# A change to a kernel

A Trainium2 kernel in raw Bass for eight cores. Each change is traced through the code before it is run; then its result is given, and at the end why.

## The inputs

From the reference program:

~~~python
kernel_name = 'mk_xattn_seq_d4_seqx_r4_e0c585'
~~~

The reference program's inputs, by name, type and shape, before any split over the cores:

~~~text
x: float32 [8, 256, 256]
ctx_1024: float32 [8, 256, 256]
mask_Bx1x1xS2_if1: int32 [8, 1, 1, 256]
mask_Bx1xSxS2_if1: int32 [8, 1, 256, 256]
L0_xattn_sa_wq: float32 [256, 256]
L0_xattn_sa_bq: float32 [256]
L0_xattn_sa_wk: float32 [256, 256]
L0_xattn_sa_bk: float32 [256]
L0_xattn_sa_wv: float32 [256, 256]
L0_xattn_sa_bv: float32 [256]
L0_xattn_sa_wo: float32 [256, 256]
L0_xattn_sa_bo: float32 [256]
L0_xattn_ca_wq: float32 [256, 256]
L0_xattn_ca_bq: float32 [256]
L0_xattn_ca_wk: float32 [256, 256]
L0_xattn_ca_bk: float32 [256]
L0_xattn_ca_wv: float32 [256, 256]
L0_xattn_ca_bv: float32 [256]
L0_xattn_ca_wo: float32 [256, 256]
L0_xattn_ca_bo: float32 [256]
L0_xattn_ffn_w1: float32 [1024, 256]
L0_xattn_ffn_b1: float32 [1024]
L0_xattn_ffn_w2: float32 [256, 1024]
L0_xattn_ffn_b2: float32 [256]
L0_xattn_ln1_g: float32 [256]
L0_xattn_ln1_b: float32 [256]
L0_xattn_ln2_g: float32 [256]
L0_xattn_ln2_b: float32 [256]
L0_xattn_ln3_g: float32 [256]
L0_xattn_ln3_b: float32 [256]
L1_xattn_e_wq: float32 [256, 256]
L1_xattn_e_wk: float32 [256, 256]
L1_xattn_e_wv: float32 [256, 256]
L1_xattn_e_wm: float32 [256, 256]
L1_xattn_e_w1: float32 [256, 512]
L1_xattn_e_w2: float32 [512, 256]
L1_xattn_e_g1: float32 [256]
L1_xattn_e_b1: float32 [256]
L1_xattn_e_g2: float32 [256]
L1_xattn_e_b2: float32 [256]
L1_xattn_d_wq0: float32 [256, 256]
L1_xattn_d_wk0: float32 [256, 256]
L1_xattn_d_wv0: float32 [256, 256]
L1_xattn_d_wm0: float32 [256, 256]
L1_xattn_d_wq1: float32 [256, 256]
L1_xattn_d_wk1: float32 [256, 256]
L1_xattn_d_wv1: float32 [256, 256]
L1_xattn_d_wm1: float32 [256, 256]
L1_xattn_d_w1: float32 [256, 512]
L1_xattn_d_w2: float32 [512, 256]
L1_xattn_d_g0: float32 [256]
L1_xattn_d_b0: float32 [256]
L1_xattn_d_g1: float32 [256]
L1_xattn_d_b1: float32 [256]
L1_xattn_d_g2: float32 [256]
L1_xattn_d_b2: float32 [256]
L2_xattn_sa_ln_g: float32 [256]
L2_xattn_sa_ln_b: float32 [256]
L2_xattn_sa_in_w: float32 [768, 256]
L2_xattn_sa_in_b: float32 [768]
L2_xattn_sa_out_w: float32 [256, 256]
L2_xattn_sa_out_b: float32 [256]
L2_xattn_ca_q_ln_g: float32 [256]
L2_xattn_ca_q_ln_b: float32 [256]
L2_xattn_ca_kv_ln_g: float32 [256]
L2_xattn_ca_kv_ln_b: float32 [256]
L2_xattn_ca_in_w: float32 [768, 256]
L2_xattn_ca_in_b: float32 [768]
L2_xattn_ca_out_w: float32 [256, 256]
L2_xattn_ca_out_b: float32 [256]
L2_xattn_moe_ln_g: float32 [256]
L2_xattn_moe_ln_b: float32 [256]
L2_xattn_router_w: float32 [8, 256]
L2_xattn_router_b: float32 [8]
L2_xattn_e_fc1_w: float32 [8, 1024, 256]
L2_xattn_e_fc1_b: float32 [8, 1024]
L2_xattn_e_fc2_w: float32 [8, 256, 1024]
L2_xattn_e_fc2_b: float32 [8, 256]
L3_xattn_mmha_wq: float32 [256, 256]
L3_xattn_mmha_wq_b: float32 [256]
L3_xattn_mmha_wk: float32 [256, 256]
L3_xattn_mmha_wk_b: float32 [256]
L3_xattn_mmha_wv: float32 [256, 256]
L3_xattn_mmha_wv_b: float32 [256]
L3_xattn_mmha_wo: float32 [256, 256]
L3_xattn_mmha_wo_b: float32 [256]
L3_xattn_mha_wq: float32 [256, 256]
L3_xattn_mha_wq_b: float32 [256]
L3_xattn_mha_wk: float32 [256, 256]
L3_xattn_mha_wk_b: float32 [256]
L3_xattn_mha_wv: float32 [256, 256]
L3_xattn_mha_wv_b: float32 [256]
L3_xattn_mha_wo: float32 [256, 256]
L3_xattn_mha_wo_b: float32 [256]
L3_xattn_ln1_g: float32 [256]
L3_xattn_ln1_b: float32 [256]
L3_xattn_ln2_g: float32 [256]
L3_xattn_ln2_b: float32 [256]
L3_xattn_ln3_g: float32 [256]
L3_xattn_ln3_b: float32 [256]
L3_xattn_ffn_w1: float32 [256, 1024]
L3_xattn_ffn_b1: float32 [1024]
L3_xattn_ffn_w2: float32 [1024, 256]
L3_xattn_ffn_b2: float32 [256]
~~~

## The kernel

This version passes the check below. Parts that the changes do not touch are left out, as marked.

~~~python
from contextlib import ExitStack
import numpy as np
import concourse.bass as bass
from concourse import mybir
F32 = mybir.dt.float32
F32R = mybir.dt.float32r
BF16 = mybir.dt.bfloat16
I32 = mybir.dt.int32
U32 = mybir.dt.uint32
ALU = mybir.AluOpType
ACT = mybir.ActivationFunctionType
AX = mybir.AxisListType
P = 128
B = 8
S = 256
D = 256
NT = S // P
NF = D // P
H = 16
DH = D // H
# ... lines 21 to 57 left out
ROW_SLOTS = 3
# ... lines 59 to 93 left out
        self.sem, self.base = sem, base
    def at(self, k):
        return self.sem, self.base + k
class Core:
    def __init__(self, nc, ctx, d):
        self.nc, self.ctx, self.d = nc, ctx, d
        sb = lambda n, s, t=F32: ctx.enter_context(nc.sbuf_tensor(n, s, t))
# ... lines 101 to 105 left out
        self.X = sb("X", [P, NT, D])
        self.C = sb("C", [P, NT, D])
        self.xn = sb("xn", [P, NT, D])
        self.ctx_in = sb("ctx_in", [P, NT, D])
        self.xb = sb("xb", [P, NT, D])
        self.y = sb("y", [P, NT, D])
        self.z = sb("z", [P, NT, D])
        self.xT = sb("xT", [P, NF, S])
        self.ctxT = sb("ctxT", [P, NF, S])
        self.ctxnT = sb("ctxnT", [P, NF, S])
        self.cT = sb("cT", [P, NF, S])
        self.ring, self.ring_lo = zip(*[two_kinds(f"w{i}", [P, UNIT]) for i in range(RING)])
        self.hi = [sb(f"w_hi{i}", [P, UNIT], F32R) for i in range(HI_SLOTS)]
        self.rows = [sb(f"rows{i}", [P, MAXROWS, D]) for i in range(ROW_SLOTS)]
        self.cols = sb("cols", [P, NCOLS])
        self.sel = sb("sel", [P, 4, G, P], F32R)
        self.ident = self.cols[:, COFF["ident"]:COFF["ident"] + P]
        self.ident_heads = self.ident.rearrange("p (g i x) -> p g i x", g=G, i=2)
        self.ident_bf = sb("ident_bf", [P, P], BF16)
        self.still = self.ident_bf[:, :].unsqueeze(1).broadcast_to([P, 2 * S // P, P])
        self.eps = sb("eps", [P, 1])
        self.exps, self.big = two_kinds("exps_sb", [P, 4 * UNIT])
        tile = lambda i: self.big[:, i * UNIT:(i + 1) * UNIT]
        self.qx = tile(0).rearrange("p (f g s) -> p f g s", f=NF, g=G)
        self.kx = [x.rearrange("p (f g s) -> p f g s", f=NF, g=G) for x in (tile(1), sb("kx_odd", [P, UNIT], F32R)[:, :])]
        self.e = [self.exps[:, (2 + i) * UNIT:(3 + i) * UNIT].rearrange("p (k g s) -> p k g s", k=NT, g=G) for i in range(2)]
        self.tile = lambda i: tile(i).rearrange("p (f s) -> p f s", s=S)
        self.hid_hi = [self.tile(1 - i) for i in range(2)]
        self.hid_lo = [self.tile(2 + i) for i in range(2)]
        self.hid_l0 = self.exps[:, 2 * UNIT:3 * UNIT].rearrange("p (f s) -> p f s", s=S)
        self.hid = sb("hid", [P, FE // P, S])
        self.qh = sb("qh", [P, NF, S], F32R)
        self.ql = sb("ql", [P, NF, S], F32R)
        self.kh = sb("kh", [P, NF, S], F32R)
        self.kl = sb("kl", [P, NF, S], F32R)
        self.xh, self.xl = self.qh, self.ql
        self.vx = sb("vx", [P, NT, NF * G, 2, 2 * DH])
        self.pv_sb = sb("pv_sb", [P, NF, 2, S])
        self.picked = sb("picked", [P, NF, S])
        self.neg = [sb(f"neg{i}", [P, NT, G]) for i in range(2)]
        self.negb = [sb(f"negb{i}", [P, NT, G, 3], BF16) for i in range(2)]
        self.rcp = sb("rcp", [P, NF, S])
        self.rcp_sums = sb("rcp_sums", [P, NF, NT, 2 * G])
# ... lines 149 to 155 stand in the diff
        self.stats = sb("stats", [P, NT, 6])
        self.mv = sb("mv", [P, NT, 2])
        self.lnv = sb("lnv", [P, NT])
        self.rstd = sb("rstd", [P, NT])
        self.ctx_stats = sb("ctx_stats", [P, NT, 6])
        self.ctx_mv = sb("ctx_mv", [P, NT, 2])
        self.ctx_lnv = sb("ctx_lnv", [P, NT])
        self.ctx_rstd = sb("ctx_rstd", [P, NT])
        self.psum = ctx.enter_context(nc.psum_tensor("psum", [P, 8, 512], F32))
        self.unit_in = [self.mark(f"unit_in{i}", 0) for i in range(RING)]
        self.unit_done = {}
    def mark(self, name, k):
        if name not in self.sems:
            self.sems[name] = self.ctx.enter_context(self.nc.semaphore(name))
            self.counts[name] = 0
        m = Mark(self.sems[name], self.counts[name])
        self.counts[name] += k
        return m
    def keep_warm(self, pe, n, bank):
        for _ in range(n):
            pe.matmul(self.psum[:, bank, :], self.ident_bf[:, :], self.still,
                      start=True, stop=True)
    def other_half(self, i):
        h = slice(HALF * (1 - i), HALF * (2 - i))
        return self.kx[i][h, :, :, :].rearrange("p f g s -> p (f g s)").bitcast(F32)
    def place(self, which, row):
        return self.sel[:, which, :, :].rearrange("p g (i n) -> p g i n", i=2)[:, :, :, row:row + DH]
    def bank(self, i, a=2):
        return self.psum[:, i, :].rearrange("p (a n) -> p a n", a=a)
    def half(self, i):
        return self.psum[:, i, 0:S]
    def col(self, name, j=0):
        c = COFF[name] + j
        return self.cols[:, c:c + 1]
    def unit(self, name):
        return self.ring[UINDEX[name] % RING]
    def unit_ready(self, name):
        i = UINDEX[name]
        return self.unit_in[i % RING].sem, 16 * (i // RING + 1)
    def row(self, layer, j):
# ... lines 196 to 199 left out
class Turn:
    BANKS = 0, 2
    def __init__(self, c, src, ready, out, ln=None, by_tile=True, takes=1):
        self.c, self.src, self.ready, self.out, self.ln = c, src, ready, out, ln
# ... lines 204 to 207 left out
    def tensor(self, pe):
# ... lines 209 to 212 left out
        for t in range(NT):
            pe.wait_ge(ready, last - self.behind[t])
            for f in range(NF):
                m = pe.transpose(c.psum[:, self.BANKS[f], t * P:(t + 1) * P], self.src[:, t, f * P:(f + 1) * P], c.ident)
# ... lines 217 to 237 left out
class SplitTurn(Turn):
    def __init__(self, c, src, ready, ln=None):
        super().__init__(c, src, ready, c.xT, ln, takes=1 if ln else 0)
# ... lines 241 to 272 left out
class Rstd:
# ... lines 274 to 279 left out
    def stats_of(self, v, t, src):
        v.bn_stats(self.c.stats[:, t, :], src).then_inc(self.stats.sem, 1)
# ... lines 282 to 291 left out
class Norm:
    def __init__(self, c, src, ready):
        self.c, self.src, self.from_ = c, src, ready
# ... lines 295 to 299 left out
    def find(self, v):
        v.wait_ge(*self.from_)
        for t in range(NT):
            self.r.stats_of(v, t, self.src[:, t, :])
        self.r.mean_var(v)
    def apply(self, v):
        c = self.c
        v.wait_ge(*self.r.rstd.at(1))
        for t in range(NT):
            v.tensor_scalar(c.xn[:, t, :], self.src[:, t, :], c.mv[:, t, 0:1], c.rstd[:, t:t + 1],
# ... lines 310 to 313 left out
class Finish:
# ... lines 315 to 324 left out
    def gpsimd(self, pool):
        c = self.c
        row = self.bias if self.kind != "inner" else self.g + 1
# ... lines 328 to 330 left out
        pool.tensor_tensor(c.xb[:, :, :], self.state[:, :, :],
                           c.row(self.layer, row).unsqueeze(1).broadcast_to([P, NT, D]), ALU.add
                           ).then_inc(self.xb.sem, 1)
    def vector(self, v):
# ... lines 335 to 342 left out
        src = out
        if self.kind == "post":
            src = [c.y[:, t, :] for t in range(NT)]
        for t in range(NT):
            v.wait_ge(*self.out_psum.at(t + 1))
            if self.kind == "post":
                v.tensor_tensor(src[t], out[t], c.xb[:, t, :], ALU.add).then_inc(self.yd.sem, 1)
                v.wait_ge(*self.yd.at(t + 1))
            self.r.stats_of(v, t, src[t])
        self.r.mean_var(v)
        v.wait_ge(*self.r.mv.at(NT))
        for t in range(NT):
            v.scalar_tensor_tensor(c.z[:, t, :], src[t], c.mv[:, t, 0:1], c.row(self.layer, self.g),
# ... lines 356 to 358 left out
        for t in range(NT):
            last = c.row(self.layer, self.g + 1) if self.kind == "post" else c.xb[:, t, :]
# ... lines 361 to 376 left out
class Attention:
    Q_BANK, K_BANK = (3, 0), (4, 5)
    ROW_BANKS, GUARD_BANK, COLUMN_BANK, PV_BANK = (0, 1, 2), 3, 4, 6
    LAST_BANK = 1
    BLOCKS = 2 * NF
    HALVES = 2
    UNITS = HALVES * NT
    def __init__(self, c, name, state_ready, bq, bk, kind, g, mask=None, ln=None, kvT=None, kv_ready=None, by_tile=True):
        self.c, self.name, self.bq, self.bk, self.mask = c, name, bq, bk, mask
        self.cross = kvT is not None
        self.SEL_K = (6, 7), ((4, 5) if self.cross else (6, 7))
        self.SEL_Q = (2, 3), ((6, 7) if self.cross else (4, 5))
        self.V_BANK = 1 if self.cross else self.PV_BANK + 1
        self.norm = Norm(c, c.X, state_ready) if ln else None
        self.turn = Turn(c, c.xn if ln else c.X, self.norm.ready if ln else state_ready, c.xT, ln, by_tile)
        self.kvT, self.kv_ready = kvT if self.cross else c.xT, kv_ready
        n = self.BLOCKS
        mk = c.mark
        self.q_psum, self.k_psum, self.v_psum = mk("q_psum", NF), mk("k_psum", NF), mk("v_psum", 1)
        self.q_hi, self.q_lo, self.k_hi, self.k_lo = mk("q_hi", NF), mk("q_lo", NF), mk("k_hi", NF), mk("k_lo", NF)
        self.q_sel, self.k_sel = mk("q_stacked", NF * G // 2), mk("k_stacked", NF * G // 2)
        self.qx_a, self.qx_v = mk("qx_act", NF), mk("qx_dve", 1)
        self.kx_a, self.kx_v = mk("kx_act", 3 if self.cross else 4), mk("kx_dve", 1)
        self.kx_at = {(0, 0): (1, 0), (0, 1): (0, 1), (1, 0): (2, 1), (1, 1): (3, 1)} if self.cross else \
                     {(0, 0): (1, 1), (0, 1): (2, 1), (1, 0): (3, 1), (1, 1): (4, 1)}
        self.vx = mk("values", 2)
        self.scores, self.maxed = mk("scores", self.UNITS * n), mk("maxed", self.UNITS * n)
        self.neg_hi, self.neg_lo = mk("neg_hi", n), mk("neg_lo", n)
        self.neg_rows, self.guards = mk("neg_rows", n), mk("guards", n)
        self.keyed, self.exps = mk("keyed_scores", self.UNITS * n), mk("exps", self.UNITS * n)
        self.pv, self.weighted, self.sums_psum = mk("pv", n), mk("weighted", 1), mk("sums_psum", NF)
        self.weighted_even = mk("weighted_even", 1)
        self.weighted_odd = mk("weighted_odd", 1)
        self.picked = mk("picked", 1 + NF)
        self.rcp, self.on = mk("reciprocal", NF), mk("normalised", NF)
        self.rcp_spread, self.rcp_psum = mk("reciprocal_spread", NF), mk("reciprocal_psum", NF)
        self.fin = Finish(c, kind, name, c.X, state_ready, 1, g)
        self.ready = self.fin.ready
        c.unit_done[name] = self.fin.out_psum.at(NT)
        self.fill = None
        self.start = None
# ... lines 418 to 424 stand in the diff
        if self.fill:
            next(self.fill[engine])
    def k_proj(self, pe, f):
        project_features(self.c, pe, self.c.half(self.K_BANK[f]), self.c.unit(self.name), NF * D, D, f, self.kvT
                         ).then_inc(self.k_psum.sem, 1)
    def q_proj(self, pe, f):
        project_features(self.c, pe, self.c.half(self.Q_BANK[f]), self.c.unit(self.name), 0, D, f, self.c.xT
                         ).then_inc(self.q_psum.sem, 1)
    def v_proj(self, pe, t):
        c = self.c
        w, out = c.unit(self.name), c.bank(self.V_BANK)
        for k in range(NF):
            a = 2 * NF * D + k * D
            m = pe.matmul(out[:, t, :], self.kvT[:, k, t * P:(t + 1) * P], w[:, a:a + D], start=k == 0, stop=k == NF - 1)
        if t == NT - 1:
            m.then_inc(self.v_psum.sem, 1)
    def own_values(self, pe, t):
        self.keys_there(pe, 1, 1)
        pe.wait_ge(*self.c.unit_ready(self.name))
        if self.fill:
            pe.wait_ge(*self.values_bank)
        self.v_proj(pe, t)
    def block(self, b):
        return b % NF, b // NF
    def keys_there(self, pe, f, i):
        a, v = self.kx_at[f, i]
        pe.wait_ge(*self.kx_a.at(a))
        pe.wait_ge(*self.kx_v.at(v))
    def stack_psum_of(self, banks, g):
        return self.c.psum[:, banks[g // 2], (g % 2) * S:(g % 2 + 1) * S]
    def stack_high(self, pe, banks, which, hi, f, gs):
        for g in gs:
            pe.matmul(self.stack_psum_of(banks, g), self.c.sel[:, which, g, :], hi[:, f, :], start=g % 2 == 0, stop=False, skip_group_check=True)
    def stack_low(self, pe, banks, which, lo, f, gs, done, mask=None):
        for g in gs:
            out = self.stack_psum_of(banks, g)
            m = pe.matmul(out, self.c.sel[:, which + 1, g, :], lo[:, f, :], start=False, stop=mask is None, skip_group_check=True)
            if mask is not None:
                m = pe.matmul(out, mask[:, S:S + P], mask[:, 0:S], start=False, stop=True, skip_group_check=True)
            if g % 2:
                m.then_inc(done.sem, 1)
    def stack_k(self, pe, f):
        c = self.c
        mask = c.key_row[0:1, :] if self.mask == "keys" else None
        if self.mask == "keys":
# ... lines 470 to 478 left out
        self.stack_low(pe, self.SEL_K[f], 2, c.kl, f, range(G), self.k_sel, mask)
# ... lines 480 to 493 left out
            pe.wait_ge(*self.k_lo.at(NF))
        pe.wait_ge(*self.q_hi.at(NF))
        self.stack_high(pe, self.SEL_Q[1], 0, self.c.qh, 1, range(G))
    def second_queries_low(self, pe):
        pe.wait_ge(*self.q_lo.at(NF))
        self.stack_low(pe, self.SEL_Q[1], 0, self.c.ql, 1, range(G), self.q_sel)
    def scores_of(self, pe, out, lhs, rhs, mask, tile, seen):
        for x in range(2):
            m = pe.matmul(out[:, x, seen], lhs(x), rhs(x)[:, seen], start=x == 0, stop=mask is None, skip_group_check=True)
        if mask is not None:
            part = mask[:, tile, :] if self.mask == "self" else mask[:, :]
            at = slice(0, S) if self.mask == "self" else slice(tile * P, (tile + 1) * P)
            m = pe.matmul(out[:, :, at], self.c.ident_bf[:, :], part.unsqueeze(1).broadcast_to([P, 2, at.stop - at.start]),
                          start=False, stop=True, skip_group_check=True)
        return m
    def place_of(self, n):
        return (n // self.UNITS, *divmod(n % self.UNITS, self.HALVES))
    def score_rows(self, pe, n):
        c = self.c
        b, t, j = self.place_of(n)
        f, i = self.block(b)
        rows = len(self.ROW_BANKS)
        if n >= rows:
            pe.wait_ge(*self.maxed.at(n - rows + 1))
        elif n == 0:
            pe.wait_ge(*self.q_lo.at(NF))
            if self.cross:
                pe.wait_ge(*self.vx.at(2))
            if self.zeros:
                pe.wait_ge(*self.zeros)
        if n == 0:
            pe.wait_ge(*self.qx_a.at(1))
            pe.wait_ge(*self.kx_a.at(1))
        elif n == 1:
            pe.wait_ge(*self.qx_v.at(1))
            self.keys_there(pe, 0, 0)
        elif t == 0 and j == 0:
            if i == 0:
                pe.wait_ge(*self.qx_a.at(f + 1))
            else:
# ... lines 534 to 540 stand in the diff
    def guard_rows(self, pe, b):
        c = self.c
        r = self.guard_row(b)
        pe.wait_ge(*self.guards.at(b))
        pe.wait_ge(*self.neg_lo.at(b + 1))
        for g in range(G):
            for t in range(NT):
                m = pe.transpose(self.guard_psum(b)[:, g, t * P:(t + 1) * P], c.negb[b % 2][:, t, g, :], c.ident_bf[:, :],
                                 tile_position=(0, r))
        m.then_inc(self.neg_rows.sem, 1)
    def guard_row(self, b):
        return HALF * self.block(b)[1] + GUARD
    def guard_psum(self, b):
        r = self.guard_row(b)
        return self.c.psum[r:r + 3, self.GUARD_BANK, :].bitcast(BF16).rearrange("p (g s) -> p g s", s=S)
    def score_columns(self, pe, x):
        c = self.c
        b, k, j = self.place_of(x)
        f, i = self.block(b)
        mask = self.masks[1] if self.masks else None
        if k == 0 and j == 0:
            pe.wait_ge(*self.guards.at(b + 1))
        if self.start and x == 0:
            pe.wait_ge(*self.start.columns_ready)
        if x < self.HALVES:
            if self.cross:
                self.keys_there(pe, 1, 1)
            else:
                pe.wait_ge(*self.qx_a.at(NF))
        else:
            pe.wait_ge(*self.exps.at(x - 1))
        self.scores_of(pe, c.bank(self.COLUMN_BANK + j), lambda x: c.kx[i][:, f, 2 * j + x, k * P:(k + 1) * P],
                       lambda x: c.qx[:, f, 2 * j + x, :], mask, k, self.queries_of(k)).then_inc(self.keyed.sem, 1)
    def values(self, pe, b, k):
        c = self.c
        f, i = self.block(b)
        if b == 0 and k == 0:
            if self.cross:
                pe.wait_ge(*self.qx_a.at(NF))
            else:
# ... lines 581 to 592 left out
    def pv_psum(self, b, row=None):
        rows = slice(0, P) if row is None else slice(row, row + 2 * DH)
# ... lines 595 to 834 left out
    def q_stacked(self, a, f):
# ... lines 836 to 838 left out
        if self.mask == "keys":
# ... lines 840 to 847 left out
    def scalar(self, a):
# ... lines 849 to 879 left out
        if self.mask == "keys":
# ... lines 881 to 883 left out
        for b in range(self.BLOCKS):
            if b >= 2:
                a.wait_ge(*self.pv.at(b - 1))
            for n in range(self.UNITS):
# ... lines 888 to 890 left out
                bias = dict(bias=c.key_bias[:, k:k + 1]) if self.mask == "keys" else {}
# ... lines 892 to 921 left out
    def spread_values(self, v, x):
# ... lines 923 to 925 left out
        src = c.bank(self.V_BANK).rearrange("p t (u x d) -> p t u x d", x=2, d=DH)
        bv = c.row(self.name, 0).rearrange("p (u x d) -> p u x d", x=2, d=DH)
        v.tensor_tensor(c.vx[:, :, :, x, x * DH:(x + 1) * DH], src[:, :, :, x, :],
# ... lines 929 to 942 left out
    def queries_stacked(self, v):
        c = self.c
        v.wait_ge(*self.q_sel.at(2))
        if self.mask == "keys":
# ... lines 947 to 963 left out
    def pick_odd(self, v, f):
# ... lines 965 to 969 left out
        src = c.pv_sb[:, f, 1, :] if f else self.pv_psum(self.BLOCKS - 2)
        v.scalar_tensor_tensor(c.picked[:, f, :], src, c.col("odd"), c.picked[:, f, :], ALU.mult, ALU.add
# ... lines 972 to 982 left out
        v.wait_ge(*self.picked.at(f + 2))
        v.tensor_tensor(c.on[:, f, :], c.picked[:, f, :], c.psum[:, self.PV_BANK + f, S:2 * S], ALU.mult).then_inc(self.on.sem, 1)
    def normalise(self, v):
        self.take_even(v)
        self.pick_even(v)
        self.take_odd(v)
        self.pick_odd(v, 0)
        self.reciprocals(v, 0)
        self.multiply(v, 0)
        self.pick_odd(v, 1)
        self.reciprocals(v, 1)
        self.multiply(v, 1)
    def vector(self, v):
        c = self.c
        if self.norm:
            self.norm.find(v)
            if self.cross:
                self.k_rest(v, 0)
            self.norm.apply(v)
        if self.cross:
            self.k_rest(v, 1)
        self.turn.vector(v)
        if self.cross:
            self.spread_values(v, 0)
            self.keys_second(v)
        for f in range(NF):
            self.q_rest(v, f)
            if self.start and f == 0:
                self.start.set_mask(v, 0)
            if not self.cross and not self.start:
                self.k_rest(v, f)
            elif self.cross and f == 0:
                self.spread_values(v, 1)
        if self.start:
            for f in range(NF):
                self.k_rest(v, f)
            self.queries_stacked(v)
            self.keys_stacked(v)
        else:
# ... lines 1022 to 1027 stand in the diff
                for j in range(self.HALVES):
# ... lines 1029 to 1036 stand in the diff
                    self.step("vector")
            if self.start and b == 0:
                self.start.set_mask(v, 1)
            v.wait_ge(*self.maxed.at(self.UNITS * (b + 1)))
            v.tensor_reduce(negb[:, :, :, 0], neg[:, :, :].unsqueeze(3), AX.X, ALU.max).then_inc(self.neg_hi.sem, 1)
            v.wait_ge(*self.neg_hi.at(b + 1))
            v.tensor_tensor(negb[:, :, :, 1], neg[:, :, :], negb[:, :, :, 0], ALU.subtract).then_inc(self.neg_lo.sem, 1)
            self.step("vector")
        for _ in range(2):
            self.step("vector")
        self.normalise(v)
        if self.next and not self.next.norm:
            self.next.k_rest(v, 0)
        self.fin.vector(v)
    def gpsimd(self, pool):
        c = self.c
        if self.start:
            self.start.double_context(pool)
        pool.wait_ge(*self.maxed.at(1))
        self.fin.gpsimd(pool)
        self.step("gpsimd")
        if self.start:
            self.start.set_keys(pool)
        for layer, *which in self.ahead:
            layer.split_ahead(pool, *which)
    def sync(self, sp):
        pass
def three_pass(pe, out, lh, ll, rh, rl, first, last):
    pe.matmul(out, lh, rh, start=first, stop=False)
    pe.matmul(out, lh, rl, start=False, stop=False)
    return pe.matmul(out, ll, rh, start=False, stop=last)
class FeedForward:
    BANKS = (1, 3, 4, 5, 6, 7)
    def __init__(self, c, name, units, hi_slots, hidden, state, state_ready, b1, kind, bias, g, ln=None, full=None):
        self.full = c.hid if full is None else full
        self.hid_hi, self.hid_lo = c.tile(0), c.tile(3)
        self.banks = len(self.BANKS)
        self.place_left = None
        self.fill = None
        self.beside = None
# ... lines 1077 to 1145 left out
    def scalar(self, a):
# ... lines 1147 to 1154 left out
        for j in range(self.n):
            a.wait_ge(*self.hid_psum.at(j + 1))
            bias = dict(bias=c.col(self.b1, j)) if self.b1 else {}
            src = c.half(self.BANKS[j % self.banks])
            a.activation(self.hid_hi[:, j, :], src, ACT.Relu, **bias).then_inc(self.hi.sem, 1)
            if j % 2 == 0:
                a.activation(self.full[:, j, :], src, ACT.Relu, **bias).then_inc(self.full_a.sem, 1)
        self.fin.scalar(a)
    def vector(self, v):
# ... lines 1164 to 1167 left out
        for j in range(self.n):
            if j % 2:
                v.wait_ge(*self.hi.at(j + 1))
                src = c.half(self.BANKS[j % self.banks])
                if self.b1:
                    i = v.tensor_scalar(self.full[:, j, :], src, c.col(self.b1, j), 0.0, ALU.add, ALU.max)
                else:
                    i = v.tensor_scalar(self.full[:, j, :], src, 0.0, None, ALU.max)
# ... lines 1176 to 1391 left out
class ContextLayers:
# ... lines 1393 to 1395 left out
    def __init__(self, c, state_ready):
# ... lines 1397 to 1399 left out
        self.exp, self.keys, self.queries = mk("exp", 2), mk("keys", 2), mk("queries", 2)
# ... lines 1401 to 1405 left out
        self.bank = c.bank(self.BANK)
# ... lines 1407 to 1412 left out
    def turn(self, pe, src, n):
        for f in range(NF):
            for t in range(NT):
                m = pe.transpose(self.bank[:, f, t * P:(t + 1) * P], src[:, t, f * P:(f + 1) * P], self.c.ident)
        m.then_inc(self.psum.sem, 1)
    def tensor(self, pe):
# ... lines 1419 to 1437 left out
        pe.wait_ge(*self.keys.at(2))
# ... lines 1439 to 1488 left out
    def scalar(self, a):
# ... lines 1490 to 1500 left out
        a.wait_ge(*self.keys.at(2))
# ... lines 1502 to 1576 left out
    def end(self, v, i):
# ... lines 1578 to 1581 left out
        for t in range(NT):
            v.scalar_tensor_tensor(self.y[i][:, t, :], self.y[i][:, t, :], c.ctx_mv[:, t, 0:1], c.row(layer, 0),
# ... lines 1584 to 1590 left out
    def gpsimd(self, pool):
        for i, (out, mark) in enumerate(((self.kt, self.keys), (self.qT, self.queries))):
# ... lines 1593 to 1599 left out
        for i, layer in enumerate(("L1e", "L1ef")):
# ... lines 1601 to 1606 left out
            pool.tensor_tensor(self.plus[i], c.C[:, :, :], c.row(layer, 1).unsqueeze(1).broadcast_to([P, NT, D]), ALU.add
                               ).then_inc(self.xb.sem, 1)
            yield
class Experts:
    NB = FE // P // 2
    BANKS = (3, 4, 5, 1)
# ... lines 1613 to 1615 left out
    def __init__(self, c, state_ready, ln):
        self.c = c
        self.norm = Norm(c, c.X, state_ready)
# ... lines 1619 to 1635 left out
        for e in range(NE):
            c.unit_done[f"E{e}1"], c.unit_done[f"E{e}2"] = self.hid_psum.at(self.NB * (e + 1)), self.out.at(e + 1)
            for m in range(2):
                ahead = e < self.AHEAD
                hi, lo = ("pool", "pool") if ahead else ("act", ("dve", "pool")[m])
                counts[m, hi, "hi"] = counts.get((m, hi, "hi"), 0) + (PIECES if ahead else 1)
                counts[m, lo, "lo"] = counts.get((m, lo, "lo"), 0) + (PIECES if lo == "pool" else 1)
# ... lines 1643 to 1658 left out
    def make_lo(self, eng, e, m, at=slice(0, UNIT)):
# ... lines 1660 to 1742 left out
    def scalar(self, a):
# ... lines 1744 to 1751 left out
        for e in range(NE):
# ... lines 1753 to 1762 left out
            for ahead, m in ((2, 0), (1, 1)):
                if e + ahead < NE and self.plan[e + ahead, m][0] == "act":
                    self.make_hi(a, lambda out, src: a.activation(out, src, ACT.Copy), e + ahead, m)
# ... lines 1766 to 1778 left out
    def vector(self, v):
# ... lines 1780 to 1786 left out
        for e in range(NE):
            if e == 0:
                self.splits(v, 0)
                v.wait_ge(*self.bias_psum.at(1))
                for t in range(NT):
                    v.tensor_tensor(c.X[:, t, :], c.X[:, t, :], c.bank(0)[:, t, :], ALU.add).then_inc(self.mixed.sem, 1)
# ... lines 1793 to 1799 left out
            for t in range(NT):
                if e == NE - 1:
                    v.wait_ge(*(self.last_first.at(1), self.out.at(NE))[t])
                v.scalar_tensor_tensor(c.X[:, t, :], self.out_psum(e, t), c.gate[:, t, e:e + 1], c.X[:, t, :],
# ... lines 1804 to 1833 left out
    def gpsimd(self, pool):
        for e in range(self.AHEAD, NE):
            for m in range(2):
                if self.plan[e, m][2] == "pool":
                    for x in range(PIECES):
                        self.make_lo(pool, e, m, piece(x))
        pool.wait_ge(self.lo_done[1]["pool"].sem, self.plan[NE - 1, 1][3])
        pool.wait_ge(*self.out.at(NE - 1))
        for x in range(PIECES):
            pool.memset(self.c.other_half(0)[:, piece(x)], 0.0).then_inc(self.zeros.sem, 1)
        pool.wait_ge(*self.zeros.at(PIECES))
    def sync(self, sp):
        pass
def program(nc, d):
    with ExitStack() as ctx:
        c = Core(nc, ctx, d)
        sb = lambda n, s, t=F32: ctx.enter_context(nc.sbuf_tensor(n, s, t))
        c.vo = sb("lin_vo", [P, NT, NF, LB])
        c.bd = sb("lin_bd", [P, NF, LB])
        c.vo_ctx = sb("lin_vo_ctx", [P, NT, NF, LB])
        c.lden = sb("lin_den_sb", [P, NT, NF, LB - P])
        c.lrcp = sb("lin_rcp_sb", [P, NT, NF, LB - P])
        c.hT = c.xT
        c.gate = sb("gate", [P, NT, NE])
        c.gateT = sb("gateT", [NE, S])
        c.b2 = sb("b2", [NE, D])
        c.lg = sb("lg", [P, NT, NE])
        c.gate_top = sb("gate_top_sb", [P, NT, 8])
        c.gate_idx = sb("gate_idx", [P, NT, 8], U32)
        c.gate_idf = sb("gate_idf", [P, NT, 8])
        c.gate_dif, c.gate_e2, c.gate_dn = (sb(f"gate_{n}", [P, NT, 1]) for n in ("dif", "e2", "dn"))
        c.gate_w = [sb(f"gate_w{j}", [P, NT, 1]) for j in range(2)]
        c.gate_one = [sb(f"gate_one{j}", [P, NT, NE]) for j in range(2)]
        c.lg_done = c.mark("logits", 1)
        mi = [x[:, :, :].bitcast(I32) for x in (c.rcp, c.on)]
        kc = c.pv_sb[:, 0, 0, 0:NT].bitcast(I32)
        kr = c.pv_sb[0:1, 1, :, :].rearrange("p i s -> p (i s)")[:, 0:S + P].bitcast(I32)
        causal = [c.z[:, i, 0:P] for i in range(2)]
        first_in = [c.mark(f"first_{n}_in", 16) for n in ("queries", "keys")]
        x_in, cols_in, ctx_in = c.mark("x_in", 16), c.mark("cols_in", 16), c.mark("context_in", 16)
# ... lines 1874 to 1880 stand in the diff
        ctx_turned, ctx_taken = c.mark("given_context_turned", 1), c.mark("given_context_taken", 1)
        zeros = c.mark("set_by_gpsimd", 7)
        c.key_set = c.mark("set_by_gpsimd", 3)
        doubled = c.mark("context_doubled", 1)
        layers = {}
        def load_unit(sp, i):
            if i >= RING:
                sp.wait_ge(*c.unit_done[UNITS[i - RING]])
            sp.dma_start(c.ring[i % RING][:, :], d["weights"][i]).then_inc(c.unit_in[i % RING].sem, 16)
        def load_rows(sp, i):
            name = RLAYERS[i]
            if i >= ROW_SLOTS:
                sp.wait_ge(*layers[RLAYERS[i - ROW_SLOTS]].ready)
            n = len(ROWS[name])
            sem = c.mark(f"rows_in{i % ROW_SLOTS}", 0).sem
            sp.dma_start(c.rows[i % ROW_SLOTS][:, 0:n, :],
                         d["rows"][ROFF[name]:ROFF[name] + n, :].partition_broadcast(P)).then_inc(sem, 16)
        class Start:
            def sync(self, sp):
                sp.dma_start(c.X[:, :, :], d["x"]).then_inc(x_in.sem, 16)
                half, part = UNIT // 2, UNIT // 4
                for i in range(2):
                    at = slice(i * part, (i + 1) * part)
                    sp.dma_start(c.ring[0][:, at], d["weights"][0][:, at]).then_inc(first_in[i].sem, 16)
                sp.dma_start(mi[0][:, :, :], d["mask_q"]).then_inc(mask_in[0].sem, 16)
                sp.dma_start(mi[1][:, :, :], d["mask_k"]).then_inc(mask_in[1].sem, 16)
                sp.dma_start(c.ctx_in[:, :, :], d["ctx"]).then_inc(ctx_in.sem, 16)
                sp.dma_start(c.ring[0][:, half:UNIT], d["weights"][0][:, half:UNIT]).then_inc(c.unit_in[0].sem, 16)
                load_rows(sp, 0)
            def scalar(self, a):
                a.dma_start(c.cols[:, :], d["cols"]).then_inc(cols_in.sem, 16)
                a.preload_act_table_set(EXP_LN)
                a.wait_ge(*cols_in.at(16))
                a.activation(c.ident_bf[:, :], c.ident, ACT.Copy).then_inc(ident_set.sem, 1)
                a.wait_ge(*sel_zero.at(1))
                for which, row in KEY_PLACES:
                    a.activation(c.place(which, row), c.ident_heads, ACT.Copy).then_inc(sel_set[1].sem, 1)
                a.wait_ge(*set_up.at(2))
            def tensor(self, pe):
                pe.wait_ge(*set_up.at(1))
                for _ in range(WARM["start"]):
                    pe.matmul(c.psum[:, 7, :], c.mask_q[:, 0, 0:P], c.mask_k[:, :, :].rearrange("p t s -> p (t s)"), start=True, stop=True)
                pe.wait_ge(*cols_in.at(16))
            def vector(self, v):
                v.memset(c.mask_q[:, :, :], 0.0)
                v.memset(c.mask_k[:, :, :], 0.0).then_inc(set_up.sem, 1)
                v.memset(c.eps[:, :], EPS).then_inc(set_up.sem, 1)
                v.wait_ge(*cols_in.at(16))
                v.wait_ge(*sel_zero.at(1))
                for which, row in QUERY_PLACES:
                    v.tensor_copy(c.place(which, row), c.ident_heads).then_inc(sel_set[0].sem, 1)
            def gpsimd(self, pool):
                pool.memset(c.sel[:, :, :, :].bitcast(F32), 0.0).then_inc(sel_zero.sem, 1)
                pool.wait_ge(*sel_zero.at(1))
                for i in range(2):
                    pool.memset(c.other_half(i), 0.0).then_inc(zeros.sem, 1)
                    pool.wait_ge(*zeros.at(i + 1))
                pool.memset(c.vx[:, :, :, :, :], 1.0).then_inc(zeros.sem, 1)
                for i in range(2):
                    pool.memset(c.negb[i][:, :, :, :], 0.0).then_inc(zeros.sem, 1)
                for vo in (c.vo, c.vo_ctx):
                    pool.memset(vo[:, :, :, P:LB], 1.0).then_inc(zeros.sem, 1)
                pool.dma_start(causal[0], d["causal_q"]).then_inc(causal_in.sem, 16)
                pool.dma_start(causal[1], d["causal_k"]).then_inc(causal_in.sem, 16)
                pool.dma_start(c.b2[:, :], d["b2"]).then_inc(c.b2_in.sem, 16)
            def set_mask(self, v, i):
                out = (c.mask_q, c.mask_k)[i]
                v.wait_ge(*mask_in[i].at(16))
                v.tensor_scalar(out[:, :, :], mi[i][:, :, :], 0.0, MASKED, ALU.is_equal, ALU.mult).then_inc(mask_set.sem, 1)
            def load_keys(self, sp):
                sp.dma_start(kc, d["key_cols"]).then_inc(key_in.sem, 16)
                sp.dma_start(kr, d["key_row"]).then_inc(key_in.sem, 16)
            def set_keys(self, pool):
                pool.wait_ge(*key_in.at(32))
                pool.tensor_scalar(c.key_bias[:, :], kc, 0.0, MASKED * SCALE, ALU.is_equal, ALU.mult).then_inc(c.key_set.sem, 1)
                pool.wait_ge(*c.key_set.at(1))
                pool.tensor_scalar(c.key_row[:, 0:S], kr[:, 0:S], 0.0, None, ALU.is_equal).then_inc(c.key_set.sem, 1)
                pool.tensor_scalar(c.key_row[:, S:S + P], kr[:, S:S + P], 0.0, MASKED, ALU.is_equal, ALU.mult).then_inc(c.key_set.sem, 1)
                pool.wait_ge(*c.key_set.at(3))
            def turn_context(self, pe):
                pe.wait_ge(*ctx_in.at(16))
                for f in range(NF):
                    for t in range(NT):
                        m = pe.transpose(c.bank(1)[:, f, t * P:(t + 1) * P], c.ctx_in[:, t, f * P:(f + 1) * P], c.ident)
                m.then_inc(ctx_turned.sem, 1)
            def take_context(self, a):
                a.wait_ge(*ctx_turned.at(1))
                a.activation(c.ctxT[:, :, :], c.bank(1), ACT.Copy).then_inc(ctx_taken.sem, 1)
            def double_context(self, pool):
# ... lines 1970 to 1977 stand in the diff
        def add(stage):
            stages.append(stage)
            return stage
        l0s = add(Attention(c, "L0s", x_in.at(16), "L0_xattn_sa_bq", "L0_xattn_sa_bk", "post", 2, mask="self", by_tile=False))
        ctxn = ContextNorm(c, ctx_taken.at(1))
        l0c = add(Attention(c, "L0c", l0s.ready, "L0_xattn_ca_bq", "L0_xattn_ca_bk", "post", 2, mask="keys",
                            kvT=c.ctxT, kv_ready=ctx_taken.at(1)))
        l0s.next, l0s.start = l0c, start
        start.first_ready = [m.at(16) for m in first_in]
        start.cast = ident_set.at(1)
# ... lines 1988 to 1993 stand in the diff
        l0s.fill_left, l0c.fill_left = context.taken.at(7), context.taken.at(10)
        l0s.values_bank = context.taken.at(2)
        l0s.fill = l0c.fill = l0f.fill = fill
        l0f.banks -= 1
        context.norm = l0f.beside = ctxn
        ctxn.place_left = context.taken.at(8)
        ctxn.bank_left = context.taken.at(11)
        l1s = add(LinearAttention(c, "L1s", c.X, l0f.ready, 0))
        l1c = add(LinearAttention(c, "L1c", c.X, l1s.ready, 0, context=c.C, context_ready=context.ready))
        l1s.next = l1c
        l1s.fill, l1s.bank_left = fill, context.taken.at(context.STEPS)
        l1df = add(FeedForward(c, "L1df", ("L1df",), (3,), 512, c.X, l1c.ready, None, "inner", None, 0))
        l2s = add(Attention(c, "L2s", l1df.ready, "@L2_xattn_sa_in_b:0", "@L2_xattn_sa_in_b:1", "pre", 0,
                            ln=ln("L2_xattn_sa_ln")))
        l2c = add(Attention(c, "L2c", l2s.ready, "@L2_xattn_ca_in_b:0", "@L2_xattn_ca_in_b:1", "pre", 0,
                            ln=ln("L2_xattn_ca_q_ln"), kvT=c.ctxnT, kv_ready=ctxn.ready))
        l2s.next = l2c
# ... lines 2011 to 2016 stand in the diff
        l3s.zeros = moe.zeros.at(PIECES)
        l3f = add(FeedForward(c, "L3f", ("L3f1", "L3f2"), (0, 1), 1024, c.X, l3c.ready, "L3_xattn_ffn_b1", "pre", 0, 0,
                              ln=ln("L3_xattn_ln3")))
        stored = c.mark("stored", 16 * NT)
        l0s.ahead = [(l0f, 0), (l0f, 1)]
        l2s.ahead = [(moe, 0, 0), (moe, 0, 1)]
        l2c.ahead = [(moe, 1, 0), (moe, 1, 1)]
        l3s.ahead = [(l3f, 0), (l3f, 1)]
        l3f.place_left = [moe.out.at(NE - 1)] * 2
        layers.update({"L0s": l0s, "L0c": l0c, "L0f": l0f, "L1e": context, "L1ef": context, "L1s": l1s, "L1c": l1c,
                       "L1df": l1df, "L2s": l2s, "L2c": l2c, "L3s": l3s, "L3c": l3c, "L3f": l3f})
        with nc.Block() as block:
            @block.sync
            def _(sp):
                start.sync(sp)
                for i in sorted(range(1, RING), key=lambda i: (UNITS[i] != "L1e", i)):
                    load_unit(sp, i)
                    if i < ROW_SLOTS:
                        load_rows(sp, i)
                start.load_keys(sp)
                row = ROW_SLOTS
                for i in range(RING, len(UNITS)):
                    load_unit(sp, i)
                    name = UNITS[i - RING]
                    name = name[:-1] if name[:-1] in ROWS else name
                    if name in ROWS and not UNITS[i - RING].endswith("f1") and row < len(RLAYERS):
                        load_rows(sp, row)
                        row += 1
                while row < len(RLAYERS):
                    load_rows(sp, row)
                    row += 1
                for t in range(NT):
                    sp.wait_ge(*l3f.fin.x_done.at(t + 1))
                    sp.dma_start(d["out"][:, t, :], c.X[:, t, :]).then_inc(stored.sem, 16)
                sp.wait_ge(*stored.at(16 * NT))
            @block.tensor
            def _(pe):
# ... lines 2054 to 2060 stand in the diff
                fill["scalar"] = context.scalar(a)
                for s in stages:
                    s.scalar(a)
            @block.vector
            def _(v):
                fill["vector"] = context.vector(v)
                for s in stages:
                    s.vector(v)
            @block.gpsimd
            def _(pool):
                fill["gpsimd"] = context.gpsimd(pool)
                for s in stages:
                    s.gpsimd(pool)
                    if s is l1s:
                        l1df.split_ahead(pool, 0)
def token_tiles(a):
    return np.ascontiguousarray(a.reshape(NT, P, a.shape[-1]).transpose(1, 0, 2))
def operand(w):
    i, o = w.shape
    return w.reshape(i // P, P, o).transpose(1, 0, 2).reshape(P, -1)
def heads():
    pick = np.zeros((P, 2, 2 * G), np.float32)
    for g in range(G):
        for i in range(2):
            pick[2 * DH * g + DH * (1 - i), i, 2 * g + i] = 1.0
    return pick.reshape(P, 4 * G)
def kernel(**inputs):
    import concourse.bacc as bacc
    from concourse.bass_utils import run_bass_kernel_spmd as launch
    a = {n: np.asarray(v) for n, v in inputs.items()}
    def vec(n):
        if n[0] == "@":
            n, j = n[1:].split(":")
            return a[n][int(j) * D:(int(j) + 1) * D]
        return a[n]
    w = []
    for x in ("sa", "ca"):
        w += [operand(a[f"L0_xattn_{x}_w{m}"].T) for m in "qkvo"]
    w += [operand(a["L0_xattn_ffn_w1"].T), operand(a["L0_xattn_ffn_w2"].T)]
    w += [operand(a[f"L1_xattn_e_w{m}"]) for m in "qkvm12"]
# ... lines 2101 to 2123 left out
    shared = {
# ... lines 2125 to 2128 left out
        "causal_q": later, "causal_k": np.ascontiguousarray(later.T),
# ... lines 2130 to 2132 left out
    for b in range(B):
        mask, keys = a["mask_Bx1xSxS2_if1"][b, 0], a["mask_Bx1x1xS2_if1"][b, 0, 0]
        maps.append({
            "x": token_tiles(a["x"][b]), "ctx": token_tiles(a["ctx_1024"][b]),
            "mask_q": token_tiles(mask), "mask_k": token_tiles(mask.T),
            "key_cols": np.ascontiguousarray(keys.reshape(NT, P).T), "key_row": np.concatenate([keys, mask_rows]).reshape(1, S + P),
# ... lines 2139 to 2146 left out
~~~

## The check

Each version is built for the chip and then run in the instruction-level simulator with its race detector on. The run must end, and the outputs must be finite and agree with the reference within bounds. A version can fail by a data race, a semaphore race, a deadlock, NaN or inf, wrong values, a read of memory that it has not written, or a refusal by the build. The simulator fills memory that was never written with NaN and refuses most reads of bytes that still belong to an earlier tile.

## Change 1, to the kernel above

~~~diff
--- before.py
+++ after.py
@@ -149,7 +149,7 @@
         self.on = sb("on", [P, NF, S])
         self.mask_q = sb("mask_q", [P, NT, S], BF16)
         self.mask_k = sb("mask_k", [P, NT, S], BF16)
-        self.causal_q = sb("causal_q", [P, P], BF16)
+        self.causal_q = sb("causal_q", [P, S], BF16)
         self.causal_k = sb("causal_k", [P, P], BF16)
         self.key_bias = sb("key_bias", [P, NT])
         self.key_row = sb("key_row", [1, S + P], F32R)
@@ -418,7 +418,10 @@
         self.next = None
         self.ahead = []
         self.zeros = None
-        self.masks = {"self": (c.mask_q, c.mask_k), "causal": (c.causal_q, c.causal_k)}.get(mask)
+        self.rows_masked = None
+        self.masks = {"self": (c.mask_q, c.mask_k), "causal": (None, c.causal_k)}.get(mask)
+        self.masked_rows = {"self": [c.mask_q[:, t, :] for t in range(NT)],
+                            "causal": [c.causal_q[:, S - (t + 1) * P:S] for t in range(NT)]}.get(mask)
     def queries_of(self, k):
         return slice(k * P if self.mask == "causal" else 0, S)
     def step(self, engine):
@@ -534,7 +537,7 @@
                 pe.wait_ge(*self.guards.at(f + 1))
             self.keys_there(pe, f, i)
         out = c.bank(self.ROW_BANKS[n % rows])
-        mask = self.masks[0] if self.masks else None
+        mask = None if self.masked_rows else self.masks[0] if self.masks else None
         seen = slice(0, (t + 1) * P if self.mask == "causal" else S)
         self.scores_of(pe, out, lambda x: c.qx[:, f, 2 * j + x, t * P:(t + 1) * P], lambda x: c.kx[i][:, f, 2 * j + x, :], mask, t, seen
                        ).then_inc(self.scores.sem, 1)
@@ -1022,6 +1025,8 @@
             if not self.cross:
                 self.keys_stacked(v)
             self.queries_stacked(v)
+        if self.rows_masked:
+            v.wait_ge(*self.rows_masked)
         for b in range(self.BLOCKS):
             neg, negb = c.neg[b % 2], c.negb[b % 2]
             for t in range(NT):
@@ -1029,8 +1034,15 @@
                     n = self.UNITS * b + self.HALVES * t + j
                     v.wait_ge(*self.scores.at(n + 1))
                     keys = (t + 1) * P if self.mask == "causal" else S
-                    v.tensor_reduce(neg[:, t, 2 * j:2 * j + 2], c.bank(self.ROW_BANKS[n % len(self.ROW_BANKS)])[:, :, 0:keys],
-                                    AX.X, ALU.max, negate=True).then_inc(self.maxed.sem, 1)
+                    row = c.bank(self.ROW_BANKS[n % len(self.ROW_BANKS)])
+                    if self.masked_rows:
+                        for x in range(2):
+                            m = v.tensor_tensor_reduce(row[:, x, 0:keys], row[:, x, 0:keys], self.masked_rows[t], -1.0, 3e38,
+                                                       ALU.add, ALU.min, neg[:, t, 2 * j + x:2 * j + x + 1])
+                        m.then_inc(self.maxed.sem, 1)
+                    else:
+                        v.tensor_reduce(neg[:, t, 2 * j:2 * j + 2], row[:, :, 0:keys],
+                                        AX.X, ALU.max, negate=True).then_inc(self.maxed.sem, 1)
                     if b == 2 and n % self.UNITS in (1, 2) and not self.cross:
                         self.spread_values(v, n % self.UNITS - 1)
                 if t == 0 and (b == 2 and self.cross or b == 3):
@@ -1874,7 +1886,7 @@
         mask_in, causal_in = [c.mark(f"{n}_mask_in", 16) for n in ("query", "key")], c.mark("causal_in", 32)
         key_in = c.mark("masked_keys_in", 32)
         c.b2_in = c.mark("b2_in", 16)
-        set_up, mask_set, causal_set = c.mark("constants_set", 2), c.mark("constants_set", 2), c.mark("causal_set", 2)
+        set_up, mask_set, causal_set = c.mark("constants_set", 2), c.mark("constants_set", 2), c.mark("causal_set", 3)
         ident_set = c.mark("set_by_scalar", 1)
         sel_set = [c.mark(n, 3) for n in ("query_selection_set", "set_by_scalar")]
         sel_zero = c.mark("set_by_gpsimd", 1)
@@ -1970,8 +1982,9 @@
                 pool.wait_ge(*ctx_in.at(16))
                 pool.tensor_tensor(c.C[:, :, :], c.ctx_in[:, :, :], c.ctx_in[:, :, :], ALU.add).then_inc(doubled.sem, 1)
                 pool.wait_ge(*causal_in.at(32))
-                for out, src in ((c.causal_q, causal[0]), (c.causal_k, causal[1])):
-                    pool.tensor_copy(out[:, :], src).then_inc(causal_set.sem, 1)
+                pool.memset(c.causal_q[:, 0:P], 0.0).then_inc(causal_set.sem, 1)
+                for out, src in ((c.causal_q[:, P:S], causal[0]), (c.causal_k[:, :], causal[1])):
+                    pool.tensor_copy(out, src).then_inc(causal_set.sem, 1)
         start = Start()
         ln = lambda n: (n + "_g", n + "_b")
         stages = [start]
@@ -1988,6 +2001,7 @@
         start.selected = [m.at(3) for m in sel_set]
         start.ready = (mask_set.at(1), zeros.at(7), ctx_taken.at(1))
         start.columns_ready = mask_set.at(2)
+        l0s.rows_masked = mask_set.at(1)
         context = ContextLayers(c, doubled.at(1))
         l0f = add(FeedForward(c, "L0f", ("L0f1", "L0f2"), (0, 1), 1024, c.X, l0c.ready, "L0_xattn_ffn_b1", "post", 0, 1, full=c.hid_l0))
         fill = dict.fromkeys(("tensor", "scalar", "vector", "gpsimd"))
@@ -2011,6 +2025,7 @@
         moe = add(Experts(c, l2c.ready, ln("L2_xattn_moe_ln")))
         l3s = add(Attention(c, "L3s", moe.ready, "L3_xattn_mmha_wq_b", "L3_xattn_mmha_wk_b", "pre", 0, mask="causal",
                             ln=ln("L3_xattn_ln1")))
+        l3s.rows_masked = causal_set.at(3)
         l3c = add(Attention(c, "L3c", l3s.ready, "L3_xattn_mha_wq_b", "L3_xattn_mha_wk_b", "pre", 0,
                             ln=ln("L3_xattn_ln2"), kvT=c.ctxT, kv_ready=ctx_taken.at(1)))
         l3s.next = l3c
@@ -2054,7 +2069,7 @@
                 fill["tensor"] = context.tensor(pe)
                 for s in stages:
                     if s is l3s:
-                        pe.wait_ge(*causal_set.at(2))
+                        pe.wait_ge(*causal_set.at(3))
                     s.tensor(pe)
             @block.scalar
             def _(a):
~~~

### Trace

1. The diff, hunk by hunk.
   - SBUF `causal_q` grows from [P,128] to [P,256] bf16, which is 256 more bytes per partition.
   - New attributes `rows_masked` and `masked_rows`. The causal `masks` becomes `(None, causal_k)`.
   - `score_rows` on TensorE passes `mask=None` where `masked_rows` exists.
   - VectorE gets a wait on `rows_masked` before the block loop.
   - `tensor_reduce` over row banks 0, 1, 2 becomes two in-place `tensor_tensor_reduce` per unit for self and causal. Only the second increments `maxed`.
   - `causal_set` counts 3. GpSimd gets a memset of `causal_q[:, 0:P]`, and its copy moves to `[:, P:S]`.
   - `l0s.rows_masked = mask_set.at(1)` and `l3s.rows_masked = causal_set.at(3)`. The TensorE wait goes from 2 to 3.

2. Size. The total cannot be formed, because lines 101 to 105 and several constants are left out. The growth is 256 bytes per partition, so the sum is skipped.

3. Which layers take the new path? L0s has `mask="self"` and its list is `mask_q[:, 0, :]`, `mask_q[:, 1, :]`, each [128,256]. L3s is causal: t=0 gives `causal_q[:, 128:256]` and t=1 gives `causal_q[:, 0:256]`. L0c has "keys" and the others have None, so `.get` gives None. For these, `masks` is None too and the old reduce stays. `score_columns` uses `self.masks[1]`, which is still `mask_k` or `causal_k`.

4. Shapes. Self: `keys` = 256 for both t, in0 `row[:, x, 0:256]` against in1 [128,256]. Causal t=0: 128 against 128. Causal t=1: 256 against 256. The output `neg[:, t, 2*j+x : 2*j+x+1]` is [128,1]. For j=0, x gives columns 0 and 1; for j=1, columns 2 and 3. These are the columns that the old slice `2 * j:2 * j + 2` filled.

5. Is the mask the same matrix? Self: the old matmul added `ident @ mask_q[:, tile, :]` over 0:S, which is `mask_q[q, k]` on query partitions. The new add reads the same elements. Causal: the old code added `causal_q` only at keys `tile*P:(tile+1)*P`. In the new layout, t=0 adds the causal block to keys 0 to 127. At t=1, columns 0 to 127 are the memset zero and columns 128 to 255 are the block. Both agree with the old sums.

6. Arithmetic. Read in the form (in0 add in1) times -1.0, reduced by min from 3e38, the result is min of -(s+m), which equals -max(s+m), the value that `negate=True` gave. The start value 3e38 is finite in fp32 and above any ordinary negated score. If the scale applied to in0 before the add, the masked entries would win the min and the guard would be wrong. The printed lines do not show the builder's argument order or that detail, and the Trainium skill does not say. This stays a residual risk; the values chosen fit the first reading.

7. Operand legality. "PSUM — Partial Sum Buffer" allows at most one tensor input from PSUM on VectorE and 4-byte writes. Here in0 is fp32 PSUM, in1 is bf16 SBUF, and the output is fp32 PSUM at the same addresses as in0. The accumulator output goes to fp32 SBUF. Only one tensor input lies in SBUF, so the two-quadrant hang does not arise. The in-place write covers exactly the input; with a PSUM operand no 2-port mode splits it in halves. Nothing here is refused by a stated rule.

8. TensorE side without the mask matmul. Unit n=0: x=0 has `start=True`, which clears the bank's bits. x=1 has `start=False` and overwrites its own columns because their bits are clear. Both have `stop=True`, with `skip_group_check=True`. VectorE now writes the bank, but such writes leave the bits alone, and the next unit in that bank begins with `start=True` again. For causal t=0, `seen` is 0:128 in each half, and VectorE touches only 0:128 of each, so no unwritten column is read.

9. Bank reuse. For n=3, TensorE waits `maxed.at(1)` before bank 0. Is `maxed` 1 met with x=0 of unit 0 still writing? Only the x=1 instruction carries the increment. VectorE is one strict FIFO on its datapath, and an engine-attached increment fires at completion of the later instruction. The start code has the same shape: `memset(mask_q)` carries no increment, `memset(mask_k)` does, and TensorE reads both after `set_up.at(1)`. A middle unit, n=8 (b=2), waits `maxed.at(6)`, meaning unit 5, which has bank 5%3=2, and 8%3=2. The last, n=15, uses bank 0 and waits `maxed.at(13)`, unit 12, also bank 0. No VectorE access of a row bank comes after its unit's increment.

10. The pair of instructions with nothing between them: x=0 writes `row[:, 0]` and its neg column, x=1 reads `row[:, 1]` and writes the next column. They are disjoint, and no scalar pointer reads the accumulator. The reader `tensor_reduce(negb..., neg...)` waits `maxed.at(self.UNITS * (b + 1))`: 4, 8, 12, 16. The count of `maxed` is still one per unit, so GpSimd's `maxed.at(1)` holds too.

11. `mask_q` before its read. `set_mask(v, 0)` runs in the `q_rest` loop at f=0, ahead of the blocks, and increments `mask_set`. That mark shares the semaphore `constants_set` after 2 counts, so `at(1)` is value 3. VectorE makes it itself from the two set-up increments and this one. Could the VectorE wait deadlock? The producer precedes it on the same queue, and needs only the mask DMA. The second `set_mask` writes `mask_k`, not `mask_q`. The wait is satisfiable, and only VectorE increments.

12. `causal_q`. GpSimd waits `causal_in` 32, memsets columns 0:128, then copies twice: three increments, total 3. The memset and copy write disjoint columns, so core skew between them is harmless. VectorE in L3s waits `causal_set.at(3)`, and so does TensorE before L3s. Full count 3 means all three are complete, with no other incrementer. `causal` lies in `c.z`; its readers stay ahead of GpSimd's `xb` work on that queue, as the added memset does not move them past it. The VectorE wait on `xb` stands in lines 335 to 342, left out.

13. Does slower VectorE work open an order that only timing kept? Row banks are handed back through `maxed`, columns through `guards` and `exps`, and `neg_hi` follows `maxed`. Within the score loop ScalarE reads the column banks, not the row banks. No printed access depends on duration.

14. Weighing. No race, uninitialised read or cycle follows from the printed lines. The riskiest new access is the in-place VectorE write into row banks 0 to 2, closed by `pe.wait_ge(*self.maxed.at(n - rows + 1))` with the increment on the second instruction. What remains is the builder's treatment of `tensor_tensor_reduce`: a refusal, or a different place for the scale. The forecast is a pass.

Verdict before the run: it passes the check (chance of passing: 76 in 100).

### Result

The version passed the check. It also gave the right result on a Trainium2 chip.

## Why change 1 passed

A near version failed with a data race:

~~~text
RaceCondition: Single-core race (core 0)
WRITE(masked_row) without proper synchronization with prior op WRITE(masked_row) which is DVE instruction #15, but this WRITE is only synchronized with DVE instructions through #12.
Prior Instruction I-4271 : DVE TENSOR_TENSOR_REDUCE_ADD_MIN wait:S[scores]>=1 out=[dt.float32@masked_row_set:[[256, 128], [1, 256]], dt.float32@neg0_set:[[8, 128], [1, 1]]] in=[dt.float32@psum_set:[[4096, 128], [1, 256]], dt.bfloat16@mask_q_set:[[512, 128], [1, 256]], 300000000000000000000000000000000000000, -1] isa_opcode=174 verify=True op_name=TENSOR_TENSOR_REDUCE_ADD_MIN rd1_en=True subdim=0 shape=CustomDveShape.TTSS imm2=0.0 row=1 perf_max=0 stateful=False 
[cut]
~~~

From that version to this one:

~~~diff
--- before.py
+++ after.py
@@ -151,5 +151,4 @@
         self.mask_k = sb("mask_k", [P, NT, S], BF16)
         self.causal_q = sb("causal_q", [P, S], BF16)
-        self.masked = sb("masked_row", [P, S])
         self.causal_k = sb("causal_k", [P, P], BF16)
         self.key_bias = sb("key_bias", [P, NT])
@@ -1039,5 +1038,5 @@
                     if self.masked_rows:
                         for x in range(2):
-                            m = v.tensor_tensor_reduce(c.masked[:, 0:keys], row[:, x, 0:keys], self.masked_rows[t], -1.0, 3e38,
+                            m = v.tensor_tensor_reduce(row[:, x, 0:keys], row[:, x, 0:keys], self.masked_rows[t], -1.0, 3e38,
                                                        ALU.add, ALU.min, neg[:, t, 2 * j + x:2 * j + x + 1])
                         m.then_inc(self.maxed.sem, 1)
~~~

The place most easily broken is the discarded elementwise output of `tensor_tensor_reduce`, which must be written somewhere. The near version sent it to one shared tensor, `c.masked[:, 0:keys]`. Every such instruction wrote the same bytes, and the instruction for x=0 carries no increment. The message shows this: a `WRITE(masked_row)` against a prior `WRITE(masked_row)` by DVE instruction #15, with the later write synchronized only through #12. The later instruction's id is cut; it is likely the x=1 partner or a near successor on the same queue. The deciding rule comes from the message: VectorE queue order alone does not order two writes of the same bytes.

The passing version writes `row[:, x, 0:keys]`, the bytes the instruction itself reads. The x=0 and x=1 halves of a bank are disjoint. Within the score loop the printed code writes a row bank again only for a later unit: TensorE first waits `maxed.at(n - rows + 1)`, which counts the x=1 instruction, and VectorE then waits `scores.at(n + 1)`. That chain orders each later VectorE write of a bank behind the earlier one. The accumulator columns `neg[:, t, 2 * j + x:2 * j + x + 1]` are disjoint within a block. The output is fp32, so the PSUM page's 4-byte write rule holds, and only one tensor input is in PSUM.

The trace in hindsight. The forecast was right. Steps 9 and 10 decided it: disjoint halves inside a pair, and bank reuse through `maxed`. Recounted: 4 units per block, 16 in all; n=3 waits 1, n=8 waits 6, n=15 waits 13; bank 2 for unit 5 and unit 8, bank 0 for unit 12 and unit 15. Step 6 rested on a guess about the argument order; the correct output settles that the scale applies after the add, with the chip run agreeing. The doubt in step 14 about a builder refusal is settled too. Step 2 formed no total; the build found space. Step 12 left the `xb` wait to omitted lines.

To carry over. When a reduction gains an elementwise output nobody reads, check where it lands: one scratch tensor shared by consecutive VectorE instructions needs a wait between the writes, while writing over each instruction's own input can reuse the handshake already guarding that buffer.
